# A change to a kernel

A Trainium2 kernel in raw Bass. Each change is traced through the code before it is run; then its result is given, and at the end why.

## The inputs

From the reference program:

~~~python
kernel_name = 'mk_recurrent_d2_jaxref_r8_782e93'
~~~

The reference program's inputs, by name, type and shape:

~~~text
L0_attn_x: float32 [8, 512, 128]
L0_attn_Wq: float32 [128, 128]
L0_attn_bq: float32 [128]
L0_attn_Wk: float32 [128, 128]
L0_attn_bk: float32 [128]
L0_attn_Wv: float32 [128, 128]
L0_attn_bv: float32 [128]
L0_attn_Wf: float32 [128, 128]
L0_attn_bf: float32 [128]
L0_ffn_centroids: float32 [64, 128]
L0_ffn_expert_biases: float32 [64]
L0_ffn_Ws_up: float32 [128, 64]
L0_ffn_Ws_down: float32 [64, 128]
L0_ffn_W_up: float32 [64, 128, 64]
L0_ffn_W_down: float32 [64, 64, 128]
L1_attn_W: float32 [512, 128]
L1_attn_b: float32 [512]
L1_attn_ln_w: float32 [128]
L1_attn_ln_b: float32 [128]
L1_ffn_router_w: float32 [8, 128]
L1_ffn_w1: float32 [8, 128, 512]
L1_ffn_w2: float32 [8, 512, 128]
~~~

## The kernel

This version passes the check below. Parts that the changes do not touch are left out, as marked.

~~~python
import numpy as np
import concourse.bass as bass
from concourse import mybir
from contextlib import ExitStack
ALU = mybir.AluOpType
ACT = mybir.ActivationFunctionType
AX = mybir.AxisListType
F32 = mybir.dt.float32
BF16 = mybir.dt.bfloat16
F16 = mybir.dt.float16
P = 128
D = 128
BATCH, SEQ = 8, 512
NTOK = BATCH * SEQ
TOK = 512
TILES = TOK // P
PASSES = BATCH // 2
CH, DH = 16, 8
GT = 32
NG = P // GT
# ... lines 21 to 26 left out
UNITS = 32
# ... lines 28 to 32 left out
class Stage:
    def __init__(self, i, p):
        self.i, self.p = i, p
    def at(self, per, k):
        return self.i * (2 * per) + (self.p * per + k)
    def own(self, per, k):
        return self.i * per + k
    def next(self):
        return Stage(self.i, 1) if self.p == 0 else Stage(self.i + 1, 0)
    def tokens(self):
        return bass.ds(self.i * (2 * TOK) + self.p * TOK, TOK)
    def first(self):
# ... lines 45 to 50 stand in the diff
        body(i)
    body(PASSES - 1)
def apart(eng):
    eng.nop(nofuse=True)
def attention_phase(nc, io, scratch, ident, identh, consts_ready, sel, sel_built):
    with ExitStack() as ctx:
        def sb(name, shape, dt=F32):
            return ctx.enter_context(nc.sbuf_tensor(name, shape, dt))
        def sem(name):
            return ctx.enter_context(nc.semaphore(name))
        wq, wk, wv, wf = (sb(f"a_w{n}", [P, D]) for n in "qkvf")
        bf = sb("a_bf", [P, 1])
        brow = [sb(f"a_b{n}row", [1, D]) for n in "qk"]
# ... lines 64 to 68 left out
        xn = [sb(f"a_xn{p}", [P, TILES, D]) for p in range(2)]
# ... lines 70 to 75 left out
        xnT = sb("a_xnT", [P, TOK])
        xh = sb("a_xh", [P, TOK], F16)
        xl = sb("a_xl", [P, TOK], F16)
        full = [sb(f"a_{n}32", [P, TOK]) for n in "qk"]
        rest = [sb(f"a_{n}rest", [P, TOK]) for n in "qk"]
        parts = [sb(f"a_{n}parts", [P, 3, TOK], BF16) for n in "qk"]
        stack = [[sb(f"a_{n}stack{p}", [KROWS, TILES, NG, CH * GT], BF16) for p in range(2)] for n in "qk"]
# ... lines 83 to 86 left out
        zeros = sb("a_zeros", [P, TOK])
        ones = sb("a_ones", [P, 2 * TOK], BF16)
        mneg = sb("a_mneg", [P, 2, NG * KT], BF16)
        mT = sb("a_mT", [P, GT], BF16)
        oT = sb("a_oT", [P, CH, 32])
# ... lines 92 to 98 stand in the diff
        cn = sb("a_cn", [P, D])
        cT = sb("a_cT", [P, TOK])
        sT = sb("a_sT", [P, TOK])
# ... lines 102 to 113 left out
        cwT = sb("a_cwT", [P, TOK], F16)
# ... lines 115 to 120 left out
        x_in = [sem(f"a_x_in{p}") for p in range(2)]
        ln_eps, c_eps = sem("a_ln_eps"), sem("a_c_eps")
# ... lines 123 to 129 stand in the diff
        small = sem("a_small")
        init = [sem(f"a_init{p}") for p in range(2)]
        vinit = [sem(f"a_vinit{p}") for p in range(2)]
        v_ready = sem("a_v_ready")
        score_full, exp_done = sem("a_score_full"), sem("a_exp_done")
# ... lines 135 to 137 left out
        pv_done = sem("a_pv_done")
        o_out, den_done = sem("a_o_out"), sem("a_den_done")
        kept = sem("a_kept")
        ctx_done, res_done = sem("a_ctx_done"), sem("a_res_done")
        c_stats, c_aggr, c_rstd, cn_done = (sem(f"a_c_{n}") for n in ("stats", "aggr", "rstd", "norm"))
        s_out = sem("a_s_out")
        biased_done, best_done, drop_done = sem("a_biased"), sem("a_best_done"), sem("a_drop_done")
        esig_done, pool_r, dve_r = sem("a_esig_done"), sem("a_pool_router"), sem("a_dve_router")
# ... lines 146 to 171 stand in the diff
            if s.last() and ahead > TILES - 1:
                return []
            return [(ahead, j) for j in js]
        def period(f):
            def body(i):
                for p in range(2):
# ... lines 178 to 184 stand in the diff
            x_t = io["x"].rearrange("(n p) d -> p n d", p=P)
            def load_x(s):
                apart(sp)
                sp.dma_start(xin[s.p][:], x_t[:, bass.ds(s.i * (2 * TILES) + s.p * TILES, TILES), :]
                             ).then_inc(x_in[s.p], 16)
            def constant_rows(p):
                sp.wait_ge(small, 4)
                reps = TILES * CH * GT * NG // (2 * TOK)
                for side in range(2):
                    sp.dma_start(stack[side][p][ROWS:MROW].rearrange("r n g x -> r (n g x)").rearrange(
                        "r (k x) -> r k x", k=reps), zeros[ROWS:MROW].bitcast(BF16).unsqueeze(1).broadcast_to(
                        [MROW - ROWS, reps, 2 * TOK])).then_inc(init[p], 16)
                sp.dma_start(stack[1][p][MROW:KROWS].rearrange("r n g x -> r (n g x)").rearrange(
# ... lines 198 to 223 stand in the diff
            def max_rows(s, tau):
                where, at = (s if tau < TILES else s.next()), tau % TILES
                sp.wait_ge(mT_done, s.at(TILES, tau + 1))
                apart(sp)
                for q in range(CH // KT):
                    sp.dma_start(stack[0][where.p][MROW:KROWS, at].rearrange(
                        "a g (k q t) -> a (g k) q t", k=KT, t=GT)[:, :, q, :], mT[GT * q:GT * q + GT]
                        ).then_inc(m_in, 16)
            def cw_store(s, n):
                sp.wait_ge(misc_free, misc_use(s, "cwT") + 1)
                apart(sp)
                sp.dma_start(scratch["cw0"][:, n.tokens()], cwT[:]).then_inc(cw_out, 16)
            def s_store(s, name, prev):
                sp.wait_ge(misc_free, misc_use(s, name) + 1)
                apart(sp)
                sp.dma_start(scratch["s0"][:, prev], sT[:]).then_inc(s_out, 16)
# ... lines 240 to 244 left out
            for cq in range(NG):
                sp.dma_start(bv[GT * cq:GT * cq + GT, :, :],
                             io["bv"].rearrange("o (k c j) -> o k c j", c=4, j=DH)[:, :, cq, :]
                             .broadcast_to([GT, KT, DH])).then_inc(w_in, 16)
            load_x(Stage(0, 1))
            constant_rows(0)
            parts_to_dram(NONE, 0)
            sp.wait_ge(init[0], 16 * 3)
            stack_in(NONE, 0, (0,))
            parts_to_dram(NONE, 1)
            stack_in(NONE, 0, (1, 2))
# ... lines 256 to 284 stand in the diff
                if tau == 3 and more:
                    cw_store(s, n)
            passes(sp, period(step))
            s_store(Stage(PASSES - 1, 1), "sT", slice(NTOK - TOK, NTOK))
            sp.wait_ge(s_out, 16 * BATCH)
            sp.wait_ge(cw_out, 16 * BATCH)
            sp.wait_ge(x_out, 32 * BATCH)
        @block.gpsimd
        def _(pool):
            def inverse_std(n):
                pool.wait_ge(ln_eps, n.at(1, 1))
                pool.tensor_tensor(rstd[:], vareps[:], neghalf[:, 0:TILES].unsqueeze(2), ALU.pow
# ... lines 297 to 325 stand in the diff
                                   ).then_inc(v_ready, 1)
            def router_bias(s, n):
                pool.wait_ge(misc_free, misc_use(s, "logits") + 1)
                pool.tensor_tensor(biased[:], aff[:], ebias[:].unsqueeze(1).broadcast_to([P, TILES, E0]),
                                   ALU.add).then_inc(biased_done, 1)
            def router_weights(s, n):
                pool.wait_ge(dve_r, n.at(5, 5))
                pool.tensor_tensor(cw[:], wsel[:], wrec[:].broadcast_to([P, TILES, E0]), ALU.mult
                                   ).then_inc(pool_r, 1)
                pool.wait_ge(pool_r, n.at(3, 1))
                pool.tensor_tensor(cwhl[:, :, 0, :], cw[:], zeros[:, 0:TILES * E0].rearrange(
                    "p (t e) -> p t e", t=TILES), ALU.add).then_inc(pool_r, 1)
                pool.wait_ge(pool_r, n.at(3, 2))
                pool.tensor_tensor(cwhl[:, :, 1, :], cw[:], cwhl[:, :, 0, :], ALU.subtract).then_inc(pool_r, 1)
            def context(s, tau):
                pool.wait_ge(den_done, s.at(TILES, tau + 1))
# ... lines 342 to 351 stand in the diff
                if not (s.first() and tau == 0):
                    pool.wait_ge(misc_full, misc_use(s, f"cn{tau - 1}" if tau else "cn3p") + 1)
                pool.wait_ge(c_rstd, s.at(TILES, tau + 1))
                apart(pool)
                pool.tensor_scalar(cn[:], res[:], cmv[:, 0:1], crstd[:], ALU.subtract, ALU.mult
# ... lines 357 to 395 stand in the diff
        @block.scalar
        def _(act):
            def take(s, name, n):
# ... lines 399 to 420 stand in the diff
                    t = int(name[2])
                    op = act.activation(cT[:, t * P:t * P + P], misc[:, :P], ACT.Copy)
                else:
                    if name == "sTp" and not (isinstance(s.i, int) and s.i == 0 and s.p == 1) or name == "sT":
                        done = s.at(16, -16) if name == "sTp" else s.at(16, 0)
                        act.wait_ge(s_out, done)
                    op = act.activation(sT[:], misc[:], ACT.Identity, bias=bf[:])
# ... lines 428 to 441 stand in the diff
                        act.wait_ge(score_full, s.at(64, 16 * tau + 4 * kt + g + 1))
                        if g == 0 and not (s.first() and 4 * tau + kt < 2):
                            act.wait_ge(pv_done, s.at(16, 4 * tau + kt - 1))
                        act.activation(probs[:, kt % 2, g, :], score[:, g % 2, :], ACT.Exp, scale=SCALE
# ... lines 446 to 452 stand in the diff
            take(last, "sT", last)
        @block.tensor
        def _(pe):
# ... lines 456 to 459 left out
            def fill(s, name, n):
                use(s, name)
                if name == "xnT":
                    pe.wait_ge(xn_ready, n.at(TILES, TILES))
                    for t in range(TILES):
                        op = pe.transpose(misc[:, t * P:t * P + P], xn[n.p][:, t, :], ident[:])
# ... lines 466 to 473 stand in the diff
                        op = pe.matmul(misc[:, t * P:t * P + P], xnT[:, t * P:t * P + P],
                                       (wq if name == "q" else wk)[:], start=False, stop=True)
                elif name == "V":
                    op = pe.matmul(misc[:], wv[:], xnT[:], start=True, stop=True)
                elif name == "logits":
                    for t in range(TILES):
                        op = pe.matmul(misc[:, t * E0:t * E0 + E0], xnT[:, t * P:t * P + P], cent[:],
                                       start=True, stop=True)
                elif name == "cwT":
                    pe.wait_ge(pool_r, n.at(3, 3))
                    for t in range(TILES):
                        op = pe.transpose(misch[:, t * P:t * P + P],
                                          cwhl[:, t, :, :].rearrange("p a e -> p (a e)"), identh[:])
                elif name[:2] == "cn":
                    t = int(name[2])
                    back = -1 if name[-1] == "p" else t
                    pe.wait_ge(cn_done, s.at(TILES, back + 1))
                    op = pe.transpose(misc[:, :P], cn[:], ident[:])
                else:
                    pe.wait_ge(misc_free, misc_use(s, "cn3p" if name == "sTp" else "cn3") + 1)
                    op = pe.matmul(misc[:], wf[:], cT[:], start=True, stop=True)
                op.then_inc(misc_full, 1)
# ... lines 496 to 516 left out
            def weighted(s, tau, kt, half):
# ... lines 518 to 523 left out
                for g in range(NG):
                    op = pe.matmul(ops[GT * g:GT * g + GT, :], vst[half][:, tau * NG + g, kt, :],
                                   probs[:, kt % 2, g, :], start=(kt == 0), stop=(kt == KT - 1),
# ... lines 527 to 537 stand in the diff
            for j in range(6):
                maxima(NONE, 1, j)
            def step(s, tau):
                for kt in range(KT):
# ... lines 542 to 550 left out
                    elif not s.first():
                        weighted(Stage(s.i, 0) if s.p else Stage(s.i - 1, 1), TILES - 1, KT - 1, 1 - s.p)
                    scores(s, tau, kt, 2)
                    if pairs:
# ... lines 555 to 561 stand in the diff
            fill(last, "cn3", last)
            fill(last, "sT", last)
        @block.vector
        def _(dve):
            def statistics(n):
                dve.wait_ge(x_in[n.p], n.own(16, 16))
                for t in range(TILES):
                    dve.bn_stats(stats[:, t, :], xin[n.p][:, t, :]).then_inc(ln_stats, 1)
                dve.wait_ge(ln_stats, n.at(TILES, TILES))
                if not (isinstance(n.i, int) and n.i == 0 and n.p == 0):
                    dve.wait_ge(xn_ready, n.at(TILES, 0))
                apart(dve)
                for t in range(TILES):
                    dve.bn_aggr(meanvar[:, t, :], stats[:, t, :]).then_inc(ln_aggr, 1)
                dve.wait_ge(ln_aggr, n.at(TILES, TILES))
                dve.tensor_scalar(vareps[:], meanvar[:, :, 1:2], LN_EPS, None, ALU.add).then_inc(ln_eps, 1)
            def normalise(n):
                dve.wait_ge(ln_rstd, n.at(1, 1))
                for t in range(TILES):
                    dve.tensor_scalar(xn[n.p][:, t, :], xin[n.p][:, t, :], meanvar[:, t, 0:1], rstd[:, t, :],
# ... lines 582 to 594 stand in the diff
                g = 2 * (j % 2)
                dve.tensor_reduce(mx[ahead % 2][:, g:g + 2, j // 2], mxps[:, j % 2, :, :], AX.X, ALU.max
                                  ).then_inc(mx_done, 1)
            def minus_maximum(s, ahead):
                m = mx[ahead % 2][:].rearrange("p g k -> p (g k)")
                dve.wait_ge(mx_done, s.at(32, 8 * ahead + 8))
                dve.tensor_scalar(mneg[:, 0, :], m, -1.0, None, ALU.mult).then_inc(mneg_done, 1)
# ... lines 602 to 608 left out
            def context(s, tau):
                dve.wait_ge(pv_done, s.at(16, 4 * tau + 4))
# ... lines 611 to 628 left out
            def largest(n):
# ... lines 630 to 633 left out
            def choose(n):
# ... lines 635 to 639 left out
            def chosen_weights(n):
# ... lines 641 to 646 left out
                dve.scalar_tensor_tensor(wsel[:], esig[:], 1.0, mask[:], ALU.add, ALU.mult).then_inc(dve_r, 1)
            def weights(n):
                dve.wait_ge(dve_r, n.at(5, 2))
                dve.tensor_reduce(wsum[:], wsel[:], AX.X, ALU.add).then_inc(dve_r, 1)
                dve.wait_ge(dve_r, n.at(5, 3))
                dve.tensor_scalar(wsume[:], wsum[:], 2e-8, None, ALU.add).then_inc(dve_r, 1)
                dve.wait_ge(dve_r, n.at(5, 4))
                dve.reciprocal(wrec[:], wsume[:]).then_inc(dve_r, 1)
            def constant_values(p):
                dve.memset(vst[p][:], 0.0).then_inc(vinit[p], 1)
                dve.wait_ge(vinit[p], 1)
                dve.memset(vst[p][:, :, :, DH:DH + 1], 1.0).then_inc(vinit[p], 1)
            dve.memset(neghalf[:], -0.5).then_inc(small, 1)
            dve.memset(zeros[:], 0.0).then_inc(small, 1)
            dve.memset(ones[:], 1.0).then_inc(small, 1)
# ... lines 662 to 673 stand in the diff
            constant_values(1)
            for j in range(8):
                maximum(NONE, 0, j)
            minus_maximum(NONE, 0)
# ... lines 678 to 689 stand in the diff
                    if later and kt == 0:
# ... lines 691 to 698 stand in the diff
                        denominators(*before)
                    if kt == 0 and pairs:
                        minus_maximum(s, tau + 1)
                    if later and kt == 1:
                        context_stats(*before)
                    if later and kt == 2:
# ... lines 705 to 715 stand in the diff
                work(last, TILES - 1)
UPC = (1, 4)
NQ = (UNITS + 1, UNITS)
SHARED = D // 2
RING = (6, 8)
# ... lines 721 to 742 left out
class Turn(Stage):
    def __init__(self, layer, i, p):
        Stage.__init__(self, i, p)
        self.layer = layer
    def n(self, counter, k):
        return self.layer * BATCH * PER[counter][0] + self.at(PER[counter][self.layer], k)
    def half(self, counter, k):
        return self.layer * PASSES * PER[counter][0] + self.own(PER[counter][self.layer], k)
    def first(self):
        return self.layer == 0 and Stage.first(self)
    def back(self):
        if self.p:
            return Turn(self.layer, self.i, 0)
        if self.layer and isinstance(self.i, int) and self.i == 0:
            return Turn(0, PASSES - 1, 1)
        return Turn(self.layer, self.i - 1, 1)
    def after_next(self):
        if isinstance(self.i, int) and self.i == PASSES - 1:
            return Turn(1, 0, self.p) if self.layer == 0 else None
        return Turn(self.layer, self.i + 1, self.p)
    def place(self, q):
        return self.p * NQ[self.layer] + q
    def tiles(self):
        return bass.ds(self.i * (2 * TILES) + self.p * TILES, TILES)
def rows(q):
    return P if q < UNITS else SHARED
# ... lines 769 to 771 left out
    for layer in range(2):
# ... lines 773 to 782 left out
    layer, k = divmod(step, 3)
# ... lines 784 to 791 left out
def mixture_phase(nc, io, scratch, ident, identh, sel):
    with ExitStack() as ctx:
        def sb(name, shape, dt=F32):
            return ctx.enter_context(nc.sbuf_tensor("m_" + name, shape, dt))
        def sem(name):
            return ctx.enter_context(nc.semaphore("m_" + name))
# ... lines 798 to 802 left out
        xh = [sb(f"xh{p}", [P, TOK], F16) for p in range(2)]
        xl = [sb(f"xl{p}", [P, TOK], F16) for p in range(2)]
# ... lines 805 to 808 left out
        hid = sb("hid", [P, max(RING), TOK])
        hidh, hidl = sb("hidh", [P, max(RING), TOK], F16), sb("hidl", [P, max(RING), TOK], F16)
# ... lines 811 to 814 left out
        zeros, neghalf = sb("zeros", [P, TOK]), sb("neghalf", [P, TILES, 1])
# ... lines 816 to 818 left out
        xn, xnT = sb("xn", [P, TILES, D]), sb("xnT", [P, TOK])
# ... lines 820 to 837 left out
        cwT = sb("cwT", [2 * E1, TOK], F16)
# ... lines 839 to 847 left out
        up_done, c_done, dn_done = sem("up_done"), sem("c_done"), sem("dn_done")
        silu_done, mul_done, hi_done, lo_done = (sem(n + "_done") for n in ("silu", "mul", "hi", "lo"))
# ... lines 850 to 853 left out
        xn_ready, split, parts_out = sem("xn_ready"), sem("split"), sem("parts_out")
# ... lines 855 to 878 left out
        def _(sp):
            def load(s):
                n = s.layer
                if n:
                    before = Turn(0, s.i, s.p)
# ... lines 884 to 891 left out
            def load_ep(s):
                n = s.layer
                if n:
                    before = Turn(0, s.i, s.p)
# ... lines 896 to 902 left out
            def load_chunk(j):
                layer, side, units, k = chunk(j)
# ... lines 905 to 923 left out
            def unit(s, q):
# ... lines 925 to 966 left out
        def _(pool):
# ... lines 968 to 975 left out
            def unit(s, q):
                k, r, r0 = s.place(q), RING[s.layer], rows(q)
# ... lines 978 to 982 left out
            def follow(b, q):
                if b.layer:
                    return
                for name in steps_at(POOL_AT, q):
# ... lines 987 to 989 left out
                    elif name == "split":
                        pool.wait_ge(act_rel, b.n("act_rel", ACT_USES.index("xnT") + 1))
                        if not b.first():
                            pool.wait_ge(parts_out, b.n("parts", 0))
                        pool.tensor_tensor(oh[:], xnT[:], zeros[:], ALU.add).then_inc(split, 1)
                        pool.wait_ge(split, b.n("two", 1))
                        pool.tensor_tensor(ol[:], xnT[:], oh[:], ALU.subtract).then_inc(split, 1)
                    elif name == "iz":
                        pool.wait_ge(gate_lin, b.n("three", 2))
                        pool.wait_ge(act_rel, b.n("act_rel", ACT_USES.index("z") + 1))
                        if not b.first():
                            pool.wait_ge(scan_done, b.n("prep", 0))
                        pool.tensor_tensor(iz[:], gl["i"][:], tg["z"][:], ALU.mult).then_inc(iz_done, 1)
# ... lines 1003 to 1005 left out
                    elif name == "s1":
                        pool.wait_ge(act_rel, b.n("act_rel", ACT_USES.index("nT") + 1))
# ... lines 1008 to 1010 left out
                        pool.tensor_tensor(s1[:], gl["o"][:], hT[:], ALU.mult).then_inc(s_done, 1)
            pool.wait_ge(dcst, 3 + E1)
# ... lines 1013 to 1018 stand in the diff
                if not (s.first() and q < min(RING)):
# ... lines 1020 to 1025 stand in the diff
                        act.wait_ge(dn_done, b.n("unit", NQ[b.layer]))
                        if not b.first():
# ... lines 1028 to 1038 left out
                    act.wait_ge(m_full, b.n("m_full", USES[0].index(name) + 1))
                    src = bank(b, name)
                    if name == "xnT":
                        if not b.first():
                            act.wait_ge(split, b.n("two", 0))
                        act.activation(xnT[:], src, ACT.Copy).then_inc(act_rel, 1)
# ... lines 1045 to 1058 left out
                    elif name == "cwT":
                        if not b.first():
                            act.wait_ge(cw_out, b.n("dma", 0))
                        act.activation(cwT[:], src.bitcast(F16)[0:2 * E1, 0:TOK], ACT.Copy).then_inc(act_rel, 1)
# ... lines 1063 to 1066 left out
            act.wait_ge(w_in, 16 * W_LOADS)
            act.activation(bgh[:, 0:3], bg[:, 0:3], ACT.Copy, scale=0.5).then_inc(bias_done, 1)
# ... lines 1069 to 1074 stand in the diff
            def down(s, q):
                n, r, r0 = s.layer, s.place(q) % RING[s.layer], rows(q)
                pe.wait_ge(lo_done, s.n("unit", q + 1))
# ... lines 1078 to 1088 left out
                pe.matmul(yps[:], wdh[n][0:r0, q, :], hidl[0:r0, r, :], start=False, stop=(q == NQ[n] - 1)
                          ).then_inc(dn_done, 1)
            def unit(s, q):
# ... lines 1092 to 1181 left out
            last = Turn(1, PASSES - 1, 1)
# ... lines 1183 to 1186 left out
        def _(dve):
# ... lines 1188 to 1193 left out
            def do_job(j):
# ... lines 1195 to 1199 left out
                layer, side, units, k = chunk(j)
# ... lines 1201 to 1203 left out
            def unit(s, q):
                k, r, r0 = s.place(q), RING[s.layer], rows(q)
                dve.wait_ge(silu_done, s.n("unit", q + 1))
                if q < UNITS and q % UPC[s.layer] == 0:
                    dve.wait_ge(c_done, s.n("c", q // UPC[s.layer] + 1))
                if not (s.first() and q < min(RING)):
                    dve.wait_ge(lo_done, s.n("unit", q - min(RING) + 1))
                if q < UNITS:
                    dve.tensor_tensor(hid[:, k % r, :], silu[:, k % r, :], cps[:, (q // UPC[s.layer]) % 2, :],
                                      ALU.mult).then_inc(mul_done, 1)
# ... lines 1214 to 1224 stand in the diff
            def wide(t):
                return t[:].broadcast_to(grid)
            def follow(b, q):
                for name in steps_at(DVE_AT, q):
                    if name == "prod":
# ... lines 1230 to 1233 left out
                        dve.tensor_tensor(prod[:], gT[:], sT[b.p][:], ALU.mult).then_inc(prod_done, 1)
# ... lines 1235 to 1348 left out
                    elif name == "cut":
# ... lines 1350 to 1354 left out
                        if not b.first():
                            dve.wait_ge(m_full, b.n("m_full", USES[0].index("cwT") + 1 - len(USES[0])))
                        dve.tensor_scalar(cwhl[:, :, 0, :], cwcut[:], 1.0, None, ALU.mult).then_inc(cut, 1)
# ... lines 1358 to 1362 left out
            dve.memset(zeros[:], 0.0).then_inc(dcst, 1)
# ... lines 1364 to 1369 left out
            last = Turn(1, PASSES - 1, 1)
            follow(last, DVE_AT["prod"])
            follow(last, DVE_AT["xadd"])
def build_program(nc, io):
# ... lines 1374 to 1380 stand in the diff
        for part in ("xh", "xl"):
            scratch[f"{part}{layer}"] = dram(f"{part}{layer}", [P, NTOK], F16)
        scratch[f"s{layer}"] = dram(f"s{layer}", [P, NTOK])
# ... lines 1384 to 1431 left out
~~~

## The check

Each version is built for the chip and then run in the instruction-level simulator with its race detector on. The run must end, and the outputs must be finite and agree with the reference within bounds. A version can fail by a data race, a semaphore race, a deadlock, NaN or inf, wrong values, a read of memory that it has not written, or a refusal by the build. The simulator fills memory that was never written with NaN and refuses most reads of bytes that still belong to an earlier tile.

## Change 1, to the kernel above

~~~diff
--- before.py
+++ after.py
@@ -45,6 +45,10 @@
         return isinstance(self.i, int) and self.i == 0 and self.p == 0
     def last(self):
         return isinstance(self.i, int) and self.i == PASSES - 1 and self.p == 1
+    def ending(self):
+        return isinstance(self.i, int) and self.i == PASSES - 1
+    def after_next(self):
+        return Stage(self.i + 1, self.p)
 def passes(eng, body):
     body(0)
     with eng.Fori(1, PASSES - 1) as i:
@@ -92,7 +96,7 @@
         rden = sb("a_rden", [P, CH, 1])
         ctx_sb = sb("a_ctx", [P, D])
         res = sb("a_res", [P, D])
-        xlast = sb("a_xlast", [P, D])
+        xkeep = sb("a_xkeep", [P, TILES, D])
         cstats = sb("a_cstats", [P, 6])
         cmv = sb("a_cmv", [P, 2])
         crstd = sb("a_crstd", [P, 1])
@@ -123,7 +127,7 @@
         ln_stats, ln_aggr, ln_rstd = sem("a_ln_stats"), sem("a_ln_aggr"), sem("a_ln_rstd")
         xn_ready = sem("a_xn_ready")
         misc_full, misc_free = sem("a_misc_full"), sem("a_misc_free")
-        first_part, split = sem("a_first_part"), sem("a_split")
+        first_part, split, xsplit = sem("a_first_part"), sem("a_split"), sem("a_xsplit")
         x_out = sem("a_x_out")
         qk_in = [sem(f"a_qk_in{p}") for p in range(2)]
         parts_out = sem("a_parts_out")
@@ -146,26 +150,31 @@
         cw_out = sem("a_cw_out")
         W_LOADS = 4 + 3 + NG + 2
         STACK_LOADS = 2 * len(TERMS)
-        MID = ["xnT", "q", "k", "cn3p", "V", "logits", "sTp", "cn0", "cn1", "cwT", "cn2"]
+        EARLY = ("xnT", "q", "k")
+        MID = ["V", "logits", "cn3p", "sTp", "xnT", "cn0", "q", "k", "cn1", "cwT", "cn2"]
         FIRST = [x for x in MID if x not in ("cn3p", "sTp")]
-        START = ["xnT", "q", "k", "V", "logits", "cwT"]
+        SIXTH = [x for x in MID if x not in EARLY]
+        START = [("xnT", 0), ("q", 0), ("k", 0), ("V", 0), ("logits", 0), ("xnT", 1), ("q", 1), ("k", 1), ("cwT", 0)]
         LAST = ["cn3p", "sTp", "cn0", "cn1", "cn2", "cn3", "sT"]
+        OFFSET = len(START) + len(FIRST) - len(MID)
         def misc_use(s, name):
-            if s is None:
-                return START.index(name)
+            if isinstance(s, str):
+                return START.index((name, int(s[-1])))
             if s.first():
                 return len(START) + FIRST.index(name)
             if s.last():
-                return len(START) - 2 + len(MID) * (BATCH - 1) + LAST.index(name)
-            return s.at(len(MID), len(START) - 2 + MID.index(name))
-        SLOTS = {(0, 1): ["xnT"], (0, 2): ["q"], (0, 3): ["k"], (1, 0): ["cn3p"], (1, 1): ["V"],
-                 (1, 2): ["logits"], (1, 3): ["sTp"], (2, 0): ["cn0"], (2, 3): ["cn1"], (3, 1): ["cwT"], (3, 3): ["cn2"]}
+                return OFFSET + len(MID) * (BATCH - 2) + len(SIXTH) + LAST.index(name)
+            return s.at(len(MID), OFFSET + (SIXTH if s.ending() else MID).index(name))
+        SLOTS = {(0, 2): ["V"], (0, 3): ["logits"], (1, 0): ["cn3p"], (1, 1): ["sTp"], (1, 3): ["xnT"],
+                 (2, 0): ["cn0"], (2, 1): ["q"], (2, 2): ["k"], (2, 3): ["cn1"], (3, 1): ["cwT"], (3, 3): ["cn2"]}
         def slot(s, tau, kt):
             names = SLOTS.get((tau, kt), [])
             skip = ("cn3p", "sTp") if s.first() else ()
-            if s.last():
-                skip = ("xnT", "q", "k", "V", "logits", "cwT")
+            if s.ending():
+                skip = EARLY + ("V", "logits", "cwT") if s.last() else EARLY
             return [x for x in names if x not in skip]
+        def prepared(s, name):
+            return s.after_next() if name in EARLY else s.next()
         def mx_pairs(s, tau, kt):
             ahead = tau + 1 if kt == 0 else tau + 2
             js = ((6, 7), (0, 1), (2, 3), (4, 5))[kt]
@@ -178,7 +187,8 @@
                     for tau in range(TILES):
                         f(Stage(i, p), tau)
             return body
-        NONE = Stage(0, 0)
+        NONE, SECOND = Stage(0, 0), Stage(0, 1)
+        PRE, PRE2 = "pre0", "pre1"
         block = ctx.enter_context(nc.Block())
         @block.sync
         def _(sp):
@@ -198,26 +208,25 @@
                     "r (k x) -> r k x", k=reps), ones[MROW:KROWS].unsqueeze(1).broadcast_to(
                     [KROWS - MROW, reps, 2 * TOK])).then_inc(init[p], 16)
             def parts_to_dram(n, side):
-                if not (isinstance(n.i, int) and n.i == 0 and n.p == 0):
-                    b = Stage(n.i, 0) if n.p else Stage(n.i - 1, 1)
-                    sp.wait_ge(qk_in[b.p], b.own(16 * STACK_LOADS, 16 * STACK_LOADS))
+                if not (isinstance(n.i, int) and n.i == 0):
+                    sp.wait_ge(qk_in[n.p], n.own(16 * STACK_LOADS, 0))
                     apart(sp)
-                sp.wait_ge(split, n.at(8, 3 * side + 3))
+                sp.wait_ge(split, n.at(6, 3 * side + 3))
                 apart(sp)
                 for a in range(3):
-                    sp.dma_start(scratch["parts"][side, a].rearrange("n p x -> p n x"),
+                    sp.dma_start(scratch["parts"][n.p, side, a].rearrange("n p x -> p n x"),
                                  parts[side][:, a, :].rearrange("p (n x) -> p n x", n=TILES)
                                  ).then_inc(parts_out, 16)
             def stack_in(n, side, which=range(3)):
                 sp.wait_ge(parts_out, n.at(96, 48 * side + 48))
                 for a in which:
-                    there = scratch["parts"][side, a].rearrange("n (g j k) x -> j (n g) (k x)", g=NG, j=DH)
+                    there = scratch["parts"][n.p, side, a].rearrange("n (g j k) x -> j (n g) (k x)", g=NG, j=DH)
                     for b in range(3):
                         r = DH * (3 * b + a if side else 3 * a + b)
                         sp.dma_start(stack[side][n.p][r:r + DH].rearrange("j n g x -> j (n g) x"), there
                                      ).then_inc(qk_in[n.p], 16)
             def x_parts_out(n):
-                sp.wait_ge(split, n.at(8, 8))
+                sp.wait_ge(xsplit, n.at(2, 2))
                 apart(sp)
                 sp.dma_start(scratch["xh0"][:, n.tokens()], xh[:]).then_inc(x_out, 16)
                 sp.dma_start(scratch["xl0"][:, n.tokens()], xl[:]).then_inc(x_out, 16)
@@ -256,29 +265,31 @@
             stack_in(NONE, 1)
             constant_rows(1)
             x_parts_out(NONE)
-            cw_store(None, NONE)
+            for side in range(2):
+                parts_to_dram(SECOND, side)
+            x_parts_out(SECOND)
+            cw_store(PRE, NONE)
             max_rows(NONE, 0)
             def step(s, tau):
-                n = s.next()
-                more = not s.last()
-                if tau == 0:
-                    if more and not (isinstance(s.i, int) and s.i == PASSES - 1):
-                        sp.wait_ge(xn_ready, s.at(TILES, TILES))
-                        load_x(Stage(s.i + 1, s.p))
-                if more or tau < TILES - 1:
-                    max_rows(s, tau + 1)
+                n, m = s.next(), s.after_next()
+                more, further = not s.last(), not s.ending()
+                if tau == 0 and further:
+                    sp.wait_ge(xn_ready, s.at(TILES, TILES))
+                    load_x(m)
                 if tau == 0 and more:
                     if not s.first():
                         sp.wait_ge(score_full, s.at(64, 0))
                     else:
                         sp.wait_ge(init[1], 16 * 3)
-                    parts_to_dram(n, 0)
-                if tau == 1 and more:
-                    stack_in(n, 0, (0,))
-                    parts_to_dram(n, 1)
-                    stack_in(n, 0, (1, 2))
+                    stack_in(n, 0)
+                if more or tau < TILES - 1:
+                    max_rows(s, tau + 1)
+                if tau == 0 and more:
                     stack_in(n, 1)
-                    x_parts_out(n)
+                if tau == 3 and further:
+                    for side in range(2):
+                        parts_to_dram(m, side)
+                    x_parts_out(m)
                 if tau == 1 and not s.first():
                     prev = bass.ds(s.i * (2 * TOK) + (s.p - 1) * TOK, TOK)
                     s_store(s, "sTp", prev)
@@ -297,29 +308,28 @@
                                    ).then_inc(ln_rstd, 1)
             def split3(s, n, side):
                 pool.wait_ge(first_part, n.at(2, side + 1))
-                if s is not None:
+                if not n.first():
                     pool.wait_ge(parts_out, n.at(96, 0))
                 f, r, pt, base = full[side], rest[side], parts[side], 3 * side
                 pool.tensor_tensor(r[:], f[:], pt[:, 0, :], ALU.subtract).then_inc(split, 1)
-                pool.wait_ge(split, n.at(8, base + 1))
+                pool.wait_ge(split, n.at(6, base + 1))
                 pool.tensor_tensor(pt[:, 1, :], r[:], zeros[:], ALU.add).then_inc(split, 1)
-                pool.wait_ge(split, n.at(8, base + 2))
+                pool.wait_ge(split, n.at(6, base + 2))
                 pool.tensor_tensor(pt[:, 2, :], r[:], pt[:, 1, :], ALU.subtract).then_inc(split, 1)
             def split_x(s, n):
                 pool.wait_ge(misc_free, misc_use(s, "xnT") + 1)
-                if s is not None:
+                if not n.first():
                     pool.wait_ge(x_out, n.at(32, 0))
-                pool.tensor_tensor(xh[:], xnT[:], zeros[:], ALU.add).then_inc(split, 1)
-                pool.wait_ge(split, n.at(8, 7))
-                pool.tensor_tensor(xl[:], xnT[:], xh[:], ALU.subtract).then_inc(split, 1)
+                pool.tensor_tensor(xh[:], xnT[:], zeros[:], ALU.add).then_inc(xsplit, 1)
+                pool.wait_ge(xsplit, n.at(2, 1))
+                pool.tensor_tensor(xl[:], xnT[:], xh[:], ALU.subtract).then_inc(xsplit, 1)
             def values(s, n):
                 pool.wait_ge(misc_free, misc_use(s, "V") + 1)
-                if s is not None:
-                    if not s.first():
-                        pool.wait_ge(pv_done, s.at(16, 0))
-                if s is None:
+                if isinstance(s, str):
                     pool.wait_ge(vinit[0], 2)
-                elif s.first():
+                elif not s.first():
+                    pool.wait_ge(pv_done, s.at(16, 0))
+                else:
                     pool.wait_ge(vinit[1], 2)
                 pool.tensor_tensor(vst[n.p][:, :, :, 0:DH], vtmp[:],
                                    bv[:].unsqueeze(1).broadcast_to([P, TOK // GT, KT, DH]), ALU.add
@@ -342,10 +352,8 @@
                 pool.tensor_tensor(ctx_sb[:].rearrange("p (c j) -> p c j", c=CH), oT[:, :, 0:DH],
                                    rden[:].broadcast_to([P, CH, DH]), ALU.mult).then_inc(ctx_done, 1)
                 pool.wait_ge(ctx_done, s.at(TILES, tau + 1))
-                if tau == TILES - 1:
-                    pool.wait_ge(kept, s.at(1, 1))
-                row = xlast[:] if tau == TILES - 1 else xn[s.p][:, tau, :]
-                pool.tensor_tensor(res[:], ctx_sb[:], row, ALU.add).then_inc(res_done, 1)
+                pool.wait_ge(kept, s.at(1, 1))
+                pool.tensor_tensor(res[:], ctx_sb[:], xkeep[:, tau, :], ALU.add).then_inc(res_done, 1)
             def context_norm(s, tau):
                 pool.wait_ge(c_eps, s.at(TILES, tau + 1))
                 pool.tensor_tensor(crstd[:], cvareps[:], neghalf[:, 0:1], ALU.pow).then_inc(c_rstd, 1)
@@ -357,39 +365,49 @@
                                    ).then_inc(cn_done, 1)
             pool.wait_ge(small, 4)
             inverse_std(NONE)
+            inverse_std(SECOND)
             pool.wait_ge(w_in, 16 * W_LOADS)
-            split3(None, NONE, 0)
-            split3(None, NONE, 1)
-            split_x(None, NONE)
-            values(None, NONE)
-            router_bias(None, NONE)
-            router_weights(None, NONE)
+            split3(PRE, NONE, 0)
+            split3(PRE, NONE, 1)
+            split_x(PRE, NONE)
+            values(PRE, NONE)
+            router_bias(PRE, NONE)
+            split3(PRE2, SECOND, 0)
+            split3(PRE2, SECOND, 1)
+            split_x(PRE2, SECOND)
+            router_weights(PRE, NONE)
             def back(s):
                 return Stage(s.i, 0) if s.p else Stage(s.i - 1, 1)
+            def keep(s):
+                pool.wait_ge(xn_ready, s.at(TILES, TILES))
+                if not s.first():
+                    pool.wait_ge(res_done, s.at(TILES, 0))
+                pool.tensor_tensor(xkeep[:].rearrange("p n d -> p (n d)"), xn[s.p][:].rearrange("p n d -> p (n d)"),
+                                   zeros[:], ALU.add).then_inc(kept, 1)
             def step(s, tau):
-                n, more = s.next(), not s.last()
-                if tau == 0 and more:
-                    inverse_std(n)
+                n, m, more, further = s.next(), s.after_next(), not s.last(), not s.ending()
+                before = (s, tau - 1) if tau else (back(s), TILES - 1)
+                if tau == 2 and further:
+                    split_x(s, m)
                 if not (s.first() and tau == 0):
-                    before = (s, tau - 1) if tau else (back(s), TILES - 1)
                     context(*before)
+                if tau == 0:
+                    keep(s)
+                if tau == 1 and further:
+                    inverse_std(m)
+                if not (s.first() and tau == 0):
                     context_norm(*before)
-                if tau == TILES - 1:
-                    pool.tensor_tensor(xlast[:], xn[s.p][:, tau, :], zeros[:, 0:D], ALU.add).then_inc(kept, 1)
                 if s.last():
                     for k in ((0,), (1,), (2,), (3, 4, 5))[tau]:
                         build_selectors(pool, sel, sel_built, k)
-                if not more:
-                    return
-                if tau == 0:
-                    split3(s, n, 0)
-                    split3(s, n, 1)
-                    split_x(s, n)
-                if tau == 1:
+                if tau == 0 and more:
                     values(s, n)
                     router_bias(s, n)
-                if tau == 2:
+                if tau == 2 and more:
                     router_weights(s, n)
+                if tau == 2 and further:
+                    split3(s, m, 0)
+                    split3(s, m, 1)
             passes(pool, period(step))
             context(Stage(PASSES - 1, 1), TILES - 1)
             context_norm(Stage(PASSES - 1, 1), TILES - 1)
@@ -399,22 +417,22 @@
                 if name in ("q", "k"):
                     side = "qk".index(name)
                     act.wait_ge(misc_free, misc_use(s, name) + 1)
-                    if s is not None:
+                    if not n.first():
                         act.wait_ge(parts_out, n.at(96, 0))
                     act.activation(parts[side][:, 0, :], full[side][:], ACT.Copy).then_inc(first_part, 1)
                     return
                 act.wait_ge(misc_full, misc_use(s, name) + 1)
                 if name == "xnT":
-                    if s is not None:
-                        act.wait_ge(split, n.at(8, 0))
+                    if not n.first():
+                        act.wait_ge(xsplit, n.at(2, 0))
                     op = act.activation(xnT[:], misc[:], ACT.Copy)
                 elif name == "logits":
-                    if s is not None:
+                    if not n.first():
                         act.wait_ge(biased_done, n.at(1, 0))
                         act.wait_ge(esig_done, n.at(1, 0))
                     op = act.activation(aff[:].rearrange("p t e -> p (t e)"), misc[:, :TILES * E0], ACT.Copy)
                 elif name == "cwT":
-                    if s is not None:
+                    if not n.first():
                         act.wait_ge(cw_out, n.at(16, 0))
                     op = act.activation(cwT[:], misch[:, :TOK], ACT.Copy)
                 elif name[:2] == "cn":
@@ -428,14 +446,14 @@
                 op.then_inc(misc_free, 1)
                 if name == "logits":
                     act.wait_ge(misc_free, misc_use(s, name) + 1)
-                    if s is not None:
+                    if not n.first():
                         act.wait_ge(dve_r, n.at(5, 2 - 5))
                     act.activation(esig[:], aff[:], ACT.Tanh, scale=0.5).then_inc(esig_done, 1)
-            take(None, START[0], NONE)
+            take(PRE, "xnT", NONE)
             act.wait_ge(w_in, 16 * W_LOADS)
-            for name in START[1:]:
+            for name, second in START[1:]:
                 if name != "V":
-                    take(None, name, NONE)
+                    take((PRE, PRE2)[second], name, (NONE, SECOND)[second])
             def step(s, tau):
                 for kt in range(KT):
                     for g in range(NG):
@@ -446,7 +464,7 @@
                                        ).then_inc(exp_done, 1)
                     for name in slot(s, tau, kt):
                         if name != "V":
-                            take(s, name, s.next())
+                            take(s, name, prepared(s, name))
             passes(act, period(step))
             last = Stage(PASSES - 1, 1)
             take(last, "cn3", last)
@@ -466,8 +484,8 @@
                 elif name in ("q", "k"):
                     if name == "q":
                         pe.wait_ge(misc_free, misc_use(s, "xnT") + 1)
-                    if s is not None:
-                        pe.wait_ge(split, n.at(8, 0))
+                    if not n.first():
+                        pe.wait_ge(split, n.at(6, 0))
                     for t in range(TILES):
                         pe.matmul(misc[:, t * P:t * P + P], onerow[:], brow["qk".index(name)][:],
                                   start=True, stop=False)
@@ -527,11 +545,11 @@
                                    skip_group_check=True)
                 op.then_inc(pv_done, 1)
             pe.wait_ge(consts_ready, 4)
-            fill(None, START[0], NONE)
+            fill(PRE, "xnT", NONE)
             pe.wait_ge(w_in, 16 * W_LOADS)
             pe.wait_ge(small, 4)
-            for name in START[1:]:
-                fill(None, name, NONE)
+            for name, second in START[1:]:
+                fill((PRE, PRE2)[second], name, (NONE, SECOND)[second])
             pe.wait_ge(init[0], 16 * 3)
             for j in range(8):
                 maxima(NONE, 0, j)
@@ -555,7 +573,7 @@
                         maxima(s, *pairs[1])
                     scores(s, tau, kt, 3)
                     for name in slot(s, tau, kt):
-                        fill(s, name, s.next())
+                        fill(s, name, prepared(s, name))
             passes(pe, period(step))
             last = Stage(PASSES - 1, 1)
             weighted(last, TILES - 1, KT - 1, 1)
@@ -582,13 +600,13 @@
                                       ALU.subtract, ALU.mult).then_inc(xn_ready, 1)
             def transpose_values(s, n):
                 dve.wait_ge(misc_full, misc_use(s, "V") + 1)
-                if s is not None:
+                if not n.first():
                     dve.wait_ge(v_ready, n.at(1, 0))
                 dve.transpose(vtmp[:].rearrange("p g k j -> p (g k j)"), misc[:]).then_inc(misc_free, 1)
             def transpose_rows(s, n, side):
                 dve.wait_ge(misc_full, misc_use(s, "qk"[side]) + 1)
-                if s is not None:
-                    dve.wait_ge(split, n.at(8, 0))
+                if not n.first():
+                    dve.wait_ge(split, n.at(6, 0))
                 dve.transpose(full[side][:], misc[:]).then_inc(misc_free, 1)
             def maximum(s, ahead, j):
                 dve.wait_ge(mx_full, s.at(32, 8 * ahead + j + 1))
@@ -662,12 +680,16 @@
             dve.memset(onerow[:], 1.0).then_inc(small, 1)
             statistics(NONE)
             normalise(NONE)
-            transpose_rows(None, NONE, 0)
-            transpose_rows(None, NONE, 1)
+            transpose_rows(PRE, NONE, 0)
+            transpose_rows(PRE, NONE, 1)
             constant_values(0)
             dve.wait_ge(small, 4)
-            transpose_values(None, NONE)
+            statistics(SECOND)
+            normalise(SECOND)
+            transpose_values(PRE, NONE)
             largest(NONE)
+            transpose_rows(PRE2, SECOND, 0)
+            transpose_rows(PRE2, SECOND, 1)
             choose(NONE)
             chosen_weights(NONE)
             weights(NONE)
@@ -678,12 +700,12 @@
             for j in range(6):
                 maximum(NONE, 1, j)
             def step(s, tau):
-                n, more = s.next(), not s.last()
+                n, m, more, further = s.next(), s.after_next(), not s.last(), not s.ending()
                 before = (s, tau - 1) if tau else (Stage(s.i, 0) if s.p else Stage(s.i - 1, 1), TILES - 1)
                 later = not (s.first() and tau == 0)
                 for kt in range(KT):
-                    if tau == 0 and kt == 0 and more:
-                        statistics(n)
+                    if tau == 0 and kt == 3 and further:
+                        statistics(m)
                     pairs = mx_pairs(s, tau, kt)
                     if pairs:
                         maximum(s, *pairs[0])
@@ -691,8 +713,8 @@
                         context(*before)
                     if later and kt == 2:
                         context_meanvar(*before)
-                    if tau == 0 and kt == 0 and more:
-                        normalise(n)
+                    if tau == 1 and kt == 1 and further:
+                        normalise(m)
                     if pairs:
                         maximum(s, *pairs[1])
                     if later and kt == 0:
@@ -705,11 +727,12 @@
                         context_vareps(*before)
                     for name in slot(s, tau, kt):
                         if name in ("q", "k"):
-                            transpose_rows(s, n, "qk".index(name))
+                            transpose_rows(s, m, "qk".index(name))
                         if name == "V":
                             transpose_values(s, n)
-                    if more and tau == 2:
-                        (largest, choose, chosen_weights, weights)[kt](n)
+                    router = {(1, 1): largest, (1, 2): choose, (1, 3): chosen_weights, (2, 0): weights}
+                    if more and (tau, kt) in router:
+                        router[tau, kt](n)
             passes(dve, period(step))
             last = Stage(PASSES - 1, 1)
             for work in (context, denominators, context_stats, context_meanvar, context_vareps):
@@ -1013,6 +1036,12 @@
             run_stages(pool, unit, follow)
         @block.scalar
         def _(act):
+            def high_part(s, q):
+                k, r, r0 = s.place(q), RING[s.layer], rows(q)
+                act.wait_ge(mul_done, s.n("unit", q + 1))
+                if not (s.first() and q < min(RING)):
+                    act.wait_ge(dn_done, s.n("unit", q - min(RING) + 1))
+                act.activation(hidh[0:r0, k % r, :], hid[0:r0, k % r, :], ACT.Copy).then_inc(hi_done, 1)
             def unit(s, q):
                 k = s.place(q)
                 act.wait_ge(up_done, s.n("unit", q + 1))
@@ -1020,6 +1049,11 @@
                     act.wait_ge(mul_done, s.n("unit", q - min(RING) + 1))
                 act.activation(silu[0:rows(q), k % RING[s.layer], :], hps[0:rows(q), k % 2, :], ACT.Silu,
                                scale=1.0 / WS).then_inc(silu_done, 1)
+                if q:
+                    high_part(s, q - 1)
+                elif not s.first():
+                    b = s.back()
+                    high_part(b, NQ[b.layer] - 1)
             def follow(b, q):
                 for name in steps_at(ACT_AT, q):
                     if name == "g":
@@ -1069,6 +1103,7 @@
             act.activation(bgh[:, 3:4], bg[:, 3:4], ACT.Copy).then_inc(bias_done, 1)
             act.wait_ge(bias_done, 2)
             run_stages(act, unit, follow)
+            high_part(Turn(1, PASSES - 1, 1), NQ[1] - 1)
             follow(Turn(1, PASSES - 1, 1), ACT_AT["g"])
         @block.tensor
         def _(pe):
@@ -1214,11 +1249,6 @@
                 else:
                     dve.tensor_scalar(hid[0:r0, k % r, :], silu[0:r0, k % r, :], WS, None, ALU.mult
                                       ).then_inc(mul_done, 1)
-                dve.wait_ge(mul_done, s.n("unit", q + 1))
-                if not (s.first() and q < min(RING)):
-                    dve.wait_ge(dn_done, s.n("unit", q - min(RING) + 1))
-                dve.tensor_scalar(hidh[0:r0, k % r, :], hid[0:r0, k % r, :], 1.0, None, ALU.mult
-                                  ).then_inc(hi_done, 1)
                 j = job_at(s, q)
                 if j is not None:
                     do_job(j)
@@ -1374,7 +1404,7 @@
     def dram(name, shape, dt=F32):
         return nc.dram_tensor("t_" + name, shape, dt, kind="Internal").ap()
     scratch = {
-        "parts": dram("parts", [2, 3, TILES, P, TOK // TILES], BF16),
+        "parts": dram("parts", [2, 2, 3, TILES, P, TOK // TILES], BF16),
         "x1": dram("x1", [NTOK, D]),
         "cw0": dram("cw0", [2 * E0, NTOK], F16), "cw1": dram("cw1", [2 * E1, NTOK], F16)}
     for layer in range(2):
~~~

### Trace

1. Inventory, in diff order.
- `Stage` gains `ending` and `after_next`.
- `xlast` [P,D] becomes `xkeep` [P,TILES,D]; `xsplit` is a new semaphore, so `split` falls from 8 to 6 per stage.
- `START`, `MID`, `SLOTS` and `misc_use` are rebuilt; q, k and xnT are now prepared two stages ahead.
- sync: `parts_to_dram` uses `scratch["parts"][n.p,...]` and a new `qk_in` wait; `stack_in` moves to tau 0, and both sides' stores to tau 3.
- gpsimd: `keep`, `inverse_std(m)`, `split3(s, m, ...)` and `split_x(s, m)` change place.
- scalar, tensor and vector: `s is not None` becomes `not n.first()`, with `prepared` choosing the stage on scalar and tensor.
- Mixture: the `hidh` copy moves from vector to scalar as `high_part`.
- DRAM `parts` is doubled.

2. Numbering of `misc`. `START` has 9 entries, `FIRST` 9 and `MID` 11, so `OFFSET` = 7. Stage (0,0) takes uses 9..17. Stage (0,1) starts at 11+7 = 18. Stage (2,1) ends at 55+7+10 = 72. Stage (3,0) starts at 66+7 = 73 with 8 `SIXTH` names, up to 80. The last stage starts at 7+66+8 = 81. The order of `SLOTS` by (tau, kt) equals `MID`. The numbering is contiguous, so no wrong index comes from it. The body of `use` is left out.

3. Is `xnT` overwritten too early? In stage s, V and logits of n run at (0,2) and (0,3), and xnT of m at (1,3). xnT of n was written at (1,3) of the stage before, or in the prologue for SECOND. Scalar's copy waits on `misc_full` of a later tensor fill; the Trainium skill's TensorE page says matmuls complete in program order, so V and logits have been read. The pool's earlier reads are held by `act.wait_ge(xsplit, n.at(2, 0))`. At the end, stage (3,0) needs V of (3,1), whose xnT was prepared in (2,1).

4. `xkeep` and `xn`. `keep(s)` waits `res_done` at `s.at(TILES, 0)`, so the preceding stage's tile 3 has been read. Every `context` waits `kept` at `s.at(1, 1)`. Can `normalise(m)` overwrite `xn[s.p]` before `keep` reads it? It waits `ln_rstd`, which pool raises in `inverse_std(m)` at tau 1, after `context(s, 0)` has itself waited `kept`. Closed by that wait. The operands are [P,512] fp32 against `zeros` [P,512], all SBUF: legal on gpsimd.

5. Deadlock over the new order. In the prologue tensor fills xnT0, q0, k0, V0, logits0, xnT1, q1, k1, cwT0; scalar takes the same order without V. Vector does `statistics(SECOND)` and `normalise(SECOND)` before V0; they need `x_in[1]`, loaded on sync after the weights, and `inverse_std(SECOND)`, which pool issues second. Neither needs V0. q1 needs `parts_out` ≥ 96, which the first stores on sync supply. In a middle stage pool runs context, keep and context_norm, then values (V at (0,2)) and router_bias (logits at (0,3)). `inverse_std(m)` at tau 1 needs statistics at (0,3); `split_x` at tau 2 needs xnT at (1,3). Weights at (2,0) precede cwT at (3,1). No cycle appears among the printed lines.

6. Is DRAM `parts` reused safely? Stores for m = (i+1,p) wait `qk_in[p]` ≥ (i+1)·288, that is, all 18 loads for each earlier stage of this parity. Those loads were issued in the stage before s. Write-after-read is closed. `stack_in(n)` at tau 0 waits `score_full` at `s.at(64, 0)`, which covers the preceding stage's scores from that stack, or `init[1]` in the first stage.

7. Does `stack_in(n, 0)` really wait for side 0's stores? The line is `sp.wait_ge(parts_out, n.at(96, 48 * side + 48))`. All six stores of a stage increment the one semaphore `parts_out`. In the old step, sync issued `parts_to_dram(n, 0)`, then `stack_in(n, 0, (0,))` waited for 48, and only then came `parts_to_dram(n, 1)`. At that wait only side 0's three stores could supply the count. The prologue keeps this for NONE: 48, then 96.

8. The new order for SECOND: `for side in range(2): parts_to_dram(SECOND, side)` issues six stores, taking `parts_out` from 96 towards 192. Between the two sides there is only a wait on `split` (12 for side 1). Does `split` imply that side 0's stores have landed? `split3(PRE2, SECOND, 1)` waits `first_part` and `parts_out` ≥ `n.at(96, 0)` = 96, which is NONE's total. Scalar's take of k waits the same 96. So nothing orders side 0's completion before side 1's issue.

9. Then sync does `x_parts_out(SECOND)`, `cw_store(PRE, NONE)`, `max_rows(NONE, 0)` and, in step (0,0) tau 0, `load_x`, the `init[1]` wait and `stack_in(SECOND, 0)`. Its wait is `n.at(96, 48)` = 144. Six stores of 16 may be outstanding at this point. The value 144 can come from side 0's three stores, or from two of them plus one of side 1, or from side 1's three alone. None of the waits between names `parts_out`: `cw_store` and `max_rows` wait on other semaphores, and `x_parts_out` waits only on `xsplit`.

10. Could the shared sync queue settle it? The Trainium skill's DMA page says that completion is not FIFO per issuing engine, and that two DMAs in flight on one semaphore can fill each other's count. The queue therefore gives no closure. Each later stage repeats it: tau 3 issues both sides for m, and the next stage's tau 0 waits only n·96+48 before reading `scratch["parts"][n.p, 0, a]`. For m = (1,0) the wait is 240 while up to 288 is pending. The resulting data hazard is a load of side 0 with its store unfinished. The wait for side 1, at 96, is whole.

11. Remaining places. `high_part(s, q-1)` follows silu of q and waits `mul_done` of q, which vector raises from silu of q-1: no cycle in the printed lines. The `hid` reuse still waits `lo_done`, which follows `hi_done` through the pool lines left out. The vector wait on `mul_done` removed with the copy has its counterpart in `high_part`. The last unit is covered by `high_part(Turn(1, PASSES - 1, 1), NQ[1] - 1)`. A ScalarE Copy into fp16 SBUF is legal. `x_out`, `cw_out` and `s_out` are still waited for in full before the next store is issued.

12. Weighing. The numbering, buffer lifetimes and order of engines hold on the printed lines. The one open fault is the half-count wait on `parts_out` at 144 in the first stage, which increments of either side can meet. It belongs to the program order rather than to a lucky schedule, and the unordered read of DRAM `parts` is its consequence. The forecast is that the race detector reports the semaphore wait first. The remaining doubt is whether the checker takes one queue's DMAs as completing in order.

Verdict before the run: it fails with a semaphore race (chance of passing: 21 in 100).

### Result

The version failed with a semaphore race.

~~~text
SemaphoreRace: SP (I-165) waits for semaphore $119 a_parts_out >= 144, which can be met by SP (I-139) (incremented it to 112), SP (I-140) (incremented it to 128), SP (I-141) (incremented it to 144) and also by SP (I-144) (incremented it to 160), SP (I-145) (incremented it to 176), SP (I-146) (incremented it to 192): on hardware the wait may pass after either.
~~~

## Trying a fix

Step 9 found this: SP's I-165 is the 144 wait of `stack_in(SECOND, 0)`; I-139 to I-141 are side 0's stores, I-144 to I-146 side 1's. The repair tried here waits for all six, 192, while keeping `NONE`'s 48, whose side 1 is issued later.

~~~diff
--- before.py
+++ after.py
@@ -219,5 +219,5 @@
                                  ).then_inc(parts_out, 16)
             def stack_in(n, side, which=range(3)):
-                sp.wait_ge(parts_out, n.at(96, 48 * side + 48))
+                sp.wait_ge(parts_out, n.at(96, 48 * side + 48 if n.first() else 96))
                 for a in which:
                     there = scratch["parts"][n.p, side, a].rearrange("n (g j k) x -> j (n g) (k x)", g=NG, j=DH)
~~~

Every stage after `NONE` now waits for its full `parts_out` total before either side is read, and the stores of `m` are issued only later, at tau 3, so no foreign increment can fill the count. All six stores precede the wait in sync's order, so it adds no cycle. `NONE` keeps 48 and 96 with exactly that many issued. The remaining risk is a second fault hidden behind the first, perhaps in left-out waits on `qk_in` or in `high_part`. Chance of passing: 82 in 100.

The patched version passed the check.

The run confirms that waiting for the stage's full total on `parts_out` removes the race; the patched version was not run on a chip. The patch cures the fault and keeps the change's early stores. It gives up one overlap: after `NONE`, side 0's loads can no longer start while side 1's stores are still landing. `NONE` still waits for 48 and then 96, but the words "with exactly that many issued" above do not hold for each of its waits: `stack_in(NONE, 0, (1, 2))` waits for 48 again after `parts_to_dram(NONE, 1)` has been issued. That second wait is sound because `stack_in(NONE, 0, (0,))` had already waited for side 0's 48 before side 1's stores were issued, so their increments come after the ones it counts. The printed lines show no other place to mend.

## Why change 1 failed

The deciding rule is on the Trainium skill's DMA page: completion is not FIFO per issuing engine, and two DMAs in flight on one semaphore can fill each other's count. Before the change, `parts_to_dram(n, 1)` was issued only after `stack_in(n, 0, (0,))` had waited, so only side 0 could supply the half count. By that rule a chip could also load side 0 of `scratch["parts"]` before its stores land (not run).

The trace in hindsight. The forecast before the run was right, and step 9 decided it. Steps 7, 8 and 10 supply the old order, the missing link between the sides and the later repeat (240 against 288), and these recount correctly. Step 11 leaned on left-out pool lines for `lo_done` after `hi_done`, and said so; step 2 noted that the body of `use` is left out. The result settles step 12's doubt: the checker does not take one queue's stores as completing in order. The unfinished-store hazard of step 10 is absent from the patched version, whose full-count wait needs every store of the stage.

To carry over. When a change batches DMAs that earlier had a wait between them, recount each partial wait on their shared semaphore: it is sound only if nothing issued beyond the wanted transfers can supply the count.
